# A change to a kernel

A Trainium2 kernel in raw Bass. Each change is traced through the code before it is run; then its result is given, and at the end why.

## The inputs

From the reference program:

~~~python
kernel_name = 'mk_xattn_ffn_d2_seqx_r8_39a107'
~~~

The reference program's inputs, by name, type and shape:

~~~text
x: float32 [64, 64, 256]
ctx_1024: float32 [64, 64, 128]
fside_BxSx2_0: float32 [64, 64, 2]
L0_xattn_Wq: float32 [256, 256]
L0_xattn_Wkv: float32 [128, 512]
L0_xattn_Wout: float32 [256, 256]
L0_xattn_bout: float32 [256]
L0_ffn_w_r: float32 [256]
L0_ffn_b_r: float32 []
L0_ffn_w1: float32 [256, 1024]
L0_ffn_b1: float32 [1024]
L0_ffn_w2: float32 [1024, 256]
L0_ffn_b2: float32 [256]
L1_xattn_Wq: float32 [256, 256]
L1_xattn_bq: float32 [256]
L1_xattn_Wk: float32 [128, 256]
L1_xattn_bk: float32 [256]
L1_xattn_Wv: float32 [128, 256]
L1_xattn_bv: float32 [256]
L1_xattn_Wkv_dca: float32 [128, 512]
L1_xattn_bkv_dca: float32 [512]
L1_xattn_qn_w: float32 [16]
L1_xattn_qn_b: float32 [16]
L1_xattn_kn_w: float32 [16]
L1_xattn_kn_b: float32 [16]
L1_xattn_kn_dca_w: float32 [16]
L1_xattn_kn_dca_b: float32 [16]
L1_xattn_Wo: float32 [256, 256]
L1_xattn_bo: float32 [256]
L1_ffn_gate_w: float32 [64, 256]
L1_ffn_wg: float32 [64, 256, 96]
L1_ffn_wu: float32 [64, 256, 96]
L1_ffn_wd: float32 [64, 96, 256]
~~~

## The kernel

This version passes the check below. Parts that the changes do not touch are left out, as marked.

~~~python
from contextlib import ExitStack
import numpy as np
import concourse.bass as bass
import concourse.mybir as mybir
F32 = mybir.dt.float32
U32 = mybir.dt.uint32
ALU = mybir.AluOpType
ACT = mybir.ActivationFunctionType
AX = mybir.AxisListType
P = 128
B, S, D = 64, 64, 256
C = 128
T = B * S
NT = T // P
KC = D // P
# ... lines 16 to 25 left out
FC = F // P
# ... lines 27 to 35 left out
E, TOPK, I, CAP = 64, 8, 96, 64
NP_E = E // 2
ROW = D + E
TAKEN = -3.0e38
NB_E = NP_E // 2
RING_E = 9
GOT_E = 6
GT = 4
# ... lines 44 to 103 left out
def first_attention(nc, ins, k, bank):
    with ExitStack() as stack:
# ... lines 106 to 137 left out
        b_turn, b_qk, b_pr, b_o, b_s = bank(0), bank(1), bank(2), bank(3), bank(4, 4)
        DEPTH = 5
        k.a_x1, k.a_raw1 = a_x1, a_raw1
        PARTS = len(x_in)
# ... lines 142 to 149 left out
        def sync(sp):
            def load_x(c):
                part = slice(c * NT // PARTS, (c + 1) * NT // PARTS)
# ... lines 153 to 359 left out
        def vector(dve):
            dve.wait_ge(a_const, 16 * len(consts))
            angles = ang[:, :].rearrange("p (m f) -> p m f", f=2)
            dve.tensor_tensor(angles, stretch(pos[:, :, :].rearrange("p t a -> p (t a)"), 2), spread(freq[:, :], 2 * NT),
                              ALU.mult).then_inc(a_angles, 1)
            dve.wait_ge(a_angles, 1)
            dve.tensor_scalar(whole[:, :], ang[:, :], 1.0 / TWO_PI, ROUND, ALU.mult, ALU.add).then_inc(a_angles, 1)
            dve.wait_ge(a_angles, 2)
            dve.tensor_scalar(whole[:, :], whole[:, :], ROUND, -TWO_PI, ALU.subtract, ALU.mult).then_inc(a_angles, 1)
            dve.wait_ge(a_angles, 3)
            dve.tensor_tensor(ang[:, :], ang[:, :], whole[:, :], ALU.add).then_inc(a_angles, 1)
            dve.wait_ge(a_angles, 4)
            dve.scalar_tensor_tensor(out=mirror[:, :], in0=ang[:, :], scalar=-1.0, in1=ang[:, :],
                                     op0=ALU.mult, op1=ALU.min).then_inc(a_angles, 1)
            dve.wait_ge(a_angles, 5)
            dve.tensor_scalar(mirror[:, :], mirror[:, :], float(np.pi / 2), None, ALU.add).then_inc(a_angles, 1)
# ... lines 376 to 383 left out
            def step(n, i, u, on):
                t, a, w, f = n, n - 2, n - 3, n - 4
                v = 1 - u
                if on[0]:
                    if later(t, 2):
                        dve.wait_ge(a_xnT, t - 1)
                    dve.tensor_scalar(xn[:, u, :], tile_of(k.xres, t), column_of(k.rstd, t), column_of(k.nmr, t),
                                      ALU.mult, ALU.add).then_inc(a_xn, 1)
# ... lines 392 to 400 left out
                if on[0]:
# ... lines 402 to 405 left out
                    for dst, src, table in ((part_a, heads, cos_t), (part_b, heads[:, :, :, ::-1], sin_t)):
                        here = table[:, t, :, :] if isinstance(t, int) else table[:, bass.ds(t, 1), :, :].rearrange("p a f e -> p (a f) e")
                        dve.tensor_tensor(dst[:, u, :].rearrange("p (h f e) -> p h f e", f=HD0 // 2, e=2), src,
                                          here.rearrange("p (a f) e -> p a f e", a=1).to_broadcast([P, 2 * H0, HD0 // 2, 2]),
                                          ALU.mult).then_inc(a_rope, 1)
                if on[4]:
                    dve.wait_ge(a_out, f + 1)
                    dve.wait_ge(a_bias, f + 1)
                    dve.tensor_tensor(tile_of(k.xres, f), b_turn[:, D:2 * D], tile_of(k.xres, f), ALU.add).then_inc(a_x1, 1)
# ... lines 415 to 421 left out
                if on[3]:
# ... lines 423 to 425 left out
                    dve.tensor_tensor(att[:, v, :].rearrange("p (n h d) -> p n h d", n=NHP0, h=2),
                                      o3[:, :, 0:2 * HD0].rearrange("p n (h d) -> p n h d", h=2),
                                      rcp[:, :].rearrange("p (n h a) -> p n h a", h=2, a=1).to_broadcast([P, NHP0, 2, HD0]),
                                      ALU.mult).then_inc(a_att, 1)
            return step
        return Stage(z.signals, sync=sync, gpsimd=gpsimd, tensor=tensor, scalar=scalar, vector=vector)
def kept_feed_forward(nc, ins, k, bank):
    with ExitStack() as stack:
# ... lines 434 to 437 left out
        k.same, k.earlier, k.slot = z.sb("same", [P, P]), z.sb("earlier", [P, P]), z.sb("slot", [P, 2 * KEEP])
# ... lines 439 to 452 left out
        hid = z.sb("f_hid", [P, 2, FC, P])
# ... lines 454 to 461 left out
        b_row, b_xs, b_pick, b_h, b_y, b_back = bank(4), bank(5), bank(6), [bank(7), bank(1)], bank(0), [bank(2), bank(3)]
        k.f_centred, k.f_raw, k.f_x2, k.f_xsTc, k.f_pickTc = f_centred, f_raw, f_x2, f_xsTc, f_pickTc
        def gpsimd(pool):
            pool.memset(pick[:, :, :, :], 0.0).then_inc(f_fill, 1)
            pool.wait_ge(k.loaded, 16 * len(k.later_loads))
            pool.tensor_tensor(k.vb_col[:, :], k.vb_cols[:, 0:KC], k.vb_cols[:, KC:2 * KC], ALU.add).then_inc(k.g_vbcol, 1)
# ... lines 468 to 470 left out
            while width:
# ... lines 472 to 474 left out
                pool.tensor_tensor(dst, src[:, :, 0:width], src[:, :, width:2 * width], ALU.add).then_inc(f_centre, 1)
# ... lines 476 to 478 left out
            pool.tensor_scalar(means, means, -1.0 / HD1, None, ALU.mult).then_inc(f_centre, 1)
            pool.wait_ge(f_centre, done + 1)
            pool.tensor_tensor(heads, heads, stretch(means, HD1), ALU.add).then_inc(f_centred, 1)
        def tensor(pe):
            pe.wait_ge(k.loaded, 16 * len(k.later_loads))
            def rank_rows(q, v):
# ... lines 485 to 487 left out
                for j in range(2):
                    mm = pe.transpose(b_row[:, j * P:(j + 1) * P], score[:, v, j:j + 1].to_broadcast([P, P]), k.ident[:, :])
                mm.then_inc(f_row, 1)
            def step(n, i, u, on, ranked=False):
# ... lines 492 to 495 left out
                def up(half):
                    if later(m, 1):
                        pe.wait_ge(f_gelu, FC * (m - 1) + 4 * half + 4)
                    for c in range(4 * half, 4 * half + 4):
                        for d in range(KC):
                            mm = pe.matmul(b_h[half][:, (c % 4) * P:(c % 4 + 1) * P], k.w1[:, d, c * P:(c + 1) * P],
                                           xs_t[:, u, d, :], start=(d == 0), stop=(d == KC - 1))
                    mm.then_inc(f_h, 1)
# ... lines 504 to 506 left out
                if on[3]:
# ... lines 508 to 510 left out
                    for j in range(2):
                        rows = slice(64 * j, 64 * j + 64)
                        mm = pe.matmul(b_back[j][:, 0:D], pick_t[rows, v, j, :], ys[rows, v, :], start=True, stop=True)
                        mm.then_inc(f_returned, 1)
                if on[2]:
                    up(1)
                if on[1]:
# ... lines 518 to 521 left out
                    for j in range(2):
                        for c in range(KC):
                            mm = pe.matmul(b_xs[:, c * P + j * 64:c * P + j * 64 + 64], xn[:, v, j, c * P:(c + 1) * P],
                                           pick[:, v, j, j * 64:j * 64 + 64], start=True, stop=True)
                    mm.then_inc(f_xsT, 1)
                    for j in range(2):
                        mm = pe.transpose(b_pick[:, j * P:(j + 1) * P], pick[:, v, j, :], k.ident[:, :])
                    mm.then_inc(f_pickT, 1)
                if on[2]:
# ... lines 531 to 534 left out
                    for c in range(FC):
                        if c % 4 == 0:
                            pe.wait_ge(f_gelu, FC * m + c + 4)
                        mm = pe.matmul(b_y[:, 0:D], hid[:, u, c, :], k.w2[:, c, :], start=(c == 0), stop=(c == FC - 1))
                    mm.then_inc(f_y, 1)
            return step, rank_rows
        def scalar(act):
            act.wait_ge(k.loaded, 16 * len(k.later_loads))
            def step(n, i, u, on):
                q, m = n - 1, n - 2
                v = 1 - u
                if on[2]:
                    if later(m, 2):
                        act.wait_ge(f_y, m - 1)
                    for c in range(FC):
                        if c % 4 == 0:
                            act.wait_ge(f_h, 2 * m + c // 4 + 1)
                        act.activation(hid[:, u, c, :], b_h[c // 4][:, (c % 4) * P:(c % 4 + 1) * P], ACT.Gelu_apprx_tanh,
                                       bias=k.b1[:, c:c + 1]).then_inc(f_gelu, 1)
                if on[1]:
                    act.wait_ge(f_xsT, q + 1)
                    if later(q, 2):
                        act.wait_ge(f_h, 2 * (q - 1))
                    act.activation(xs_t[:, v, :, :].rearrange("p c s -> p (c s)"), b_xs[:, 0:KC * P],
                                   ACT.Copy).then_inc(f_xsTc, 1)
                    act.wait_ge(f_pickT, q + 1)
                    if later(q, 2):
                        act.wait_ge(f_returned, 2 * (q - 1))
                    act.activation(pick_t[:, v, :, :].rearrange("p j s -> p (j s)"), b_pick[:, 0:2 * P],
                                   ACT.Copy).then_inc(f_pickTc, 1)
            return step
        def vector(dve):
            dve.wait_ge(f_fill, 1)
            dve.wait_ge(k.loaded, 16 * len(k.later_loads))
            def step(n, i, u, on):
                r, q, m, f = n, n - 1, n - 2, n - 3
                v = 1 - u
                if on[1]:
                    dve.wait_ge(f_row, q + 1)
                    for j in range(2):
# ... lines 575 to 578 left out
                        dve.scalar_tensor_tensor(out=junk2[:, j, :], in0=row, scalar=own, in1=k.same[:, :], op0=ALU.is_gt,
                                                 op1=ALU.mult, accum_out=above[:, v, j:j + 1]).then_inc(f_above_done, 1)
                        dve.wait_ge(f_above_done, t + 1)
                        dve.scalar_tensor_tensor(out=junk2[:, j, :], in0=row, scalar=own, in1=k.earlier[:, :], op0=ALU.is_equal,
                                                 op1=ALU.mult, accum_out=tied[:, v, j:j + 1]).then_inc(f_tied_done, 1)
                    if later(q, 2):
                        dve.wait_ge(f_pickT, q - 1)
                    for j in range(2):
                        t = 2 * q + j
                        dve.wait_ge(f_tied_done, t + 1)
                        dve.tensor_scalar(pick[:, v, j, j * 64:j * 64 + 64], k.slot[:, :], above[:, v, j:j + 1],
                                          tied[:, v, j:j + 1], ALU.subtract, ALU.is_equal).then_inc(f_pick_done, 1)
                if on[3]:
                    dve.wait_ge(f_returned, 2 * f + 2)
                    for j in range(2):
                        t = 2 * f + j
                        dve.tensor_tensor(tile_of(k.xres, t), b_back[j][:, 0:D], tile_of(k.xres, t), ALU.add).then_inc(f_x2, 1)
                if on[0]:
                    if later(r, 2):
                        dve.wait_ge(f_xsT, r - 1)
                    for j in range(2):
                        t = 2 * r + j
                        dve.tensor_scalar(xn[:, u, j, :], tile_of(k.xres, t), column_of(k.rstd, t), column_of(k.nmr, t),
                                          ALU.mult, ALU.add).then_inc(f_xn_done, 1)
# ... lines 603 to 615 left out
                if on[2]:
# ... lines 617 to 619 left out
                    dve.tensor_tensor(ys[:, u, :], b_y[:, 0:D], k.b2[:, :], ALU.add).then_inc(f_ys_done, 1)
            return step
        return Stage(z.signals, gpsimd=gpsimd, tensor=tensor, scalar=scalar, vector=vector)
def second_attention(nc, ins, k, bank):
    with ExitStack() as stack:
# ... lines 625 to 642 left out
        halves = z.sb("g_halves", [P, 2, NHP1, 4, HD1])
# ... lines 644 to 655 left out
        b_turn, b_qk, b_v, b_pr = bank(4), bank(5), bank(6), bank(7)
# ... lines 657 to 685 left out
        def gpsimd(pool):
# ... lines 687 to 692 left out
            for h in range(2):
                rows = slice(64 * h, 64 * h + 64)
                for kind in range(2):
                    w = 4 * HD1 + 2 * kind + h
                    for u in range(2):
                        ones = v_bd[rows, u, :, :, w:w + 1].rearrange("p b n a -> p (b n) a")
                        pool.tensor_scalar(ones, ones, k.kind[rows, kind:kind + 1], None, ALU.add).then_inc(g_fill, 1)
                pool.wait_ge(g_fill, 4 + 4 * (h + 1))
            pool.wait_ge(k.g_obias, 1)
            def step(n, i, u, on):
                t, tk, w = n, n - 1, n - 3
                v = 1 - u
                if on[0]:
                    pool.wait_ge(g_xn_s, t + 1)
                    pool.tensor_tensor(tile_of(k.xres, t), tile_of(k.xres, t), out_bias[:, :], ALU.add).then_inc(g_bias, 1)
                if on[1]:
# ... lines 709 to 711 left out
                    pool.tensor_tensor(
# ... lines 713 to 715 left out
                        ALU.mult).then_inc(g_kbd, 1)
                if on[3]:
# ... lines 718 to 720 left out
                    pool.tensor_tensor(att[:, v, :].rearrange("p (n w) -> p n w", n=NHP1),
                                       halves[:, v, :, 0:2, :].rearrange("p n w d -> p n (w d)"),
                                       halves[:, v, :, 2:4, :].rearrange("p n w d -> p n (w d)"), ALU.add).then_inc(g_att_s, 1)
# ... lines 724 to 829 left out
        def scalar(act):
# ... lines 831 to 836 left out
            def step(n, i, u, on, squared=False):
# ... lines 838 to 855 left out
                if on[0]:
# ... lines 857 to 859 left out
                    act.activation(xn_t[:, u, :, :].rearrange("p c q -> p (c q)"), b_turn[:, 0:D], ACT.Copy).then_inc(g_xnTc, 1)
                if on[3]:
                    exps(1)
                if on[4]:
# ... lines 864 to 866 left out
                    act.activation(att_t[:, u, :, :].rearrange("p c q -> p (c q)"), b_turn[:, 0:D], ACT.Copy).then_inc(g_attTc, 1)
# ... lines 868 to 879 left out
                if on[2]:
# ... lines 881 to 883 left out
                    for h in range(2):
                        rows = slice(64 * h, 64 * h + 64)
                        act.activation(v_bd[rows, u, :, :, 0:4 * HD1].rearrange("p b n (e f d) -> p f e (b n) d", e=2, f=2)[:, h],
                                       b_v[rows, :].rearrange("p (e m d) -> p e m d", e=2, d=HD1), ACT.Copy).then_inc(g_vc, 1)
            return step, square
        def vector(dve):
            dve.wait_ge(k.f_centred, 1)
            def head(n, i, u, on):
                t, tk = n, n - 1
                v = 1 - u
                if on[0]:
                    if later(t, 2):
                        dve.wait_ge(g_xnT, t - 1)
                    dve.tensor_scalar(xn[:, u, :], tile_of(k.xres, t), column_of(k.rstd, t), column_of(k.nmr, t),
                                      ALU.mult, ALU.add).then_inc(g_xn_s, 1)
                if on[1]:
                    dve.wait_ge(g_sq_s, tk + 1)
                    dve.tensor_reduce(var[:, v, :], sq[:, v, :].rearrange("p (h d) -> p h d", d=HD1), AX.X, ALU.add).then_inc(g_var_s, 1)
            def rest(n, i, u, on):
# ... lines 903 to 910 left out
                if on[1]:
# ... lines 912 to 914 left out
                    dve.tensor_tensor(hat[:, v, :].rearrange("p (h d) -> p h d", d=HD1), qk[:, v, :].rearrange("p (h d) -> p h d", d=HD1),
                                      stretch(hrstd[:, v, :], HD1), ALU.mult).then_inc(g_hat_s, 1)
                if on[2]:
                    if later(a, 2):
                        dve.wait_ge(g_prT, 2 * a - 2)
                    for kind, cols, count in kinds:
                        dve.wait_ge(g_top_s, 2 * a + kind + 1)
                        dve.tensor_tensor(su[:, :, cols], sc[:, :, cols], stretch(top[:, kind, :], count), ALU.subtract).then_inc(g_sub_s, 1)
                if on[4]:
                    dve.wait_ge(g_out, f + 1)
                    dve.wait_ge(g_bias, f + 1)
                    dve.tensor_tensor(tile_of(k.xres, f), b_turn[:, D:2 * D], tile_of(k.xres, f), ALU.add).then_inc(g_x3, 1)
# ... lines 927 to 933 left out
                if on[3]:
# ... lines 935 to 937 left out
                    dve.tensor_tensor(halves[:, v, :, :, :],
                                      o3[:, :, 0:4 * HD1].rearrange("p n (w d) -> p n w d", d=HD1),
                                      rcp[:, :, :].rearrange("p n (w a) -> p n w a", a=1).to_broadcast([P, NHP1, 4, HD1]),
                                      ALU.mult).then_inc(g_div, 1)
                if on[0]:
# ... lines 943 to 945 left out
                    dve.tensor_tensor(qk[:, u, :], b_qk[:, :], k.wcen[:, 4 * D:6 * D], ALU.add).then_inc(g_qk_s, 1)
# ... lines 947 to 951 left out
def route(nc, ins, k, bank, table):
    with ExitStack() as stack:
        z = Scope(nc, stack)
        row = z.sb("r_row", [P, NT // GT, GT, ROW])
        xn_t = z.sb("r_xn_t", [P, 2, GT, KC, P])
        best = z.sb("r_best", [P, 2, GT, TOPK])
        neg = z.sb("r_neg", [P, 2, GT])
        marked = z.sb("r_marked", [P, 2, GT, E])
        ex = z.sb("r_ex", [P, 2, GT, E])
        chosen = z.sb("r_chosen", [P, 2, GT, E])
        total, share = z.sb("r_total", [P, 2, GT]), z.sb("r_share", [P, 2, GT])
        vals = z.sb("r_vals", [P, 2, GT, E])
# ... lines 964 to 968 left out
        b_turn, b_log, b_vals = [bank(0), bank(1)], [bank(5), bank(6)], [bank(2), bank(3)]
        k.r_found = r_found
        groups = NT // GT
# ... lines 972 to 976 left out
        def sync(sp):
            sp.wait_ge(k.g_x3, NT)
            for g in range(groups):
                sp.wait_ge(r_xn, GT * (g + 1))
                sp.wait_ge(r_w, g + 1)
                for h in range(2):
                    sp.dma_start(rows_of(table, g, h), row[:, g, h::2, :]).then_inc(k.rows_set, 16)
                load_experts(sp, ins, k, g)
        def gpsimd(pool):
            for g in range(groups):
# ... lines 987 to 989 left out
                pool.tensor_tensor(row[:, g, :, D:ROW], chosen[:, v, :, :], stretch(share[:, v, :], E),
                                   ALU.mult).then_inc(r_w, 1)
        def tensor(pe):
            def step(n):
                g = n
                if g < groups:
                    if not g:
                        pe.wait_ge(k.g_sub_s, 2 * NT)
                    for j in range(GT):
                        pe.wait_ge(r_xn, GT * g + j + 1)
                        if j % 2 == 0 and g:
                            pe.wait_ge(r_xnTc, 2 * (g - 1) + j // 2 + 1)
                        for c in range(KC):
                            m = pe.transpose(b_turn[j // 2][:, ((j % 2) * KC + c) * P:((j % 2) * KC + c + 1) * P],
                                             row[:, g, j, c * P:(c + 1) * P], k.ident[:, :])
# ... lines 1005 to 1007 left out
                if 0 <= g < groups:
                    v = g % 2
                    pe.wait_ge(r_xnTc, 2 * g + 2)
                    if g >= 2:
                        pe.wait_ge(r_marked_s, GT * (g - 1))
                        pe.wait_ge(r_ex_s, GT * (g - 1))
                    for j in range(GT):
# ... lines 1015 to 1019 left out
                if 0 <= g < groups:
# ... lines 1021 to 1024 left out
                    for p in range(GT // 2):
                        m = pe.transpose(b_vals[v][:, p * P:(p + 1) * P],
                                         vals[:, v, 2 * p:2 * p + 2, :].rearrange("p j e -> p (j e)"), k.ident[:, :])
                    m.then_inc(r_valsT, 1)
            return step
        def scalar(act):
            def normalise(g):
                act.wait_ge(k.shifted, 1 + (EARLY_R_SUMS if tile_in(g, GT - 1) < EARLY_R else LATE_R_SUMS))
                for j in range(GT):
                    t = tile_in(g, j)
                    act.activation(row[:, g, j, 0:D], tile_of(k.xres, t), ACT.Identity, bias=column_of(k.nmr, t),
                                   scale=column_of(k.rstd, t)).then_inc(r_xn, 1)
            def step(n):
                g = n
                if g < groups:
                    for h in range(2):
                        act.wait_ge(r_xnT, 2 * g + h + 1)
                        act.activation(xn_t[:, g % 2, 2 * h:2 * h + 2, :, :].rearrange("p j c q -> p (j c q)"),
                                       b_turn[h][:, :], ACT.Copy).then_inc(r_xnTc, 1)
                if n + 1 < groups:
                    normalise(n + 1)
                g = n - 1
                if 0 <= g < groups:
                    v = g % 2
                    act.wait_ge(r_neg_s, g + 1)
                    act.wait_ge(r_log, g + 1)
                    act.wait_ge(r_marked_s, GT * (g + 1))
                    if g >= 2:
                        act.wait_ge(r_chosen_s, g - 1)
                    for j in range(GT):
                        act.activation(ex[:, v, j, :], b_log[v][:, j * E:(j + 1) * E], ACT.Exp,
                                       bias=neg[:, v, j:j + 1]).then_inc(r_ex_s, 1)
                g = n - 3
                if 0 <= g < groups:
                    act.wait_ge(r_valsT, g + 1)
                    act.activation(k.found[:, g * 2 * P:(g + 1) * 2 * P], b_vals[g % 2][:, 0:2 * P], ACT.Copy).then_inc(r_found, 1)
            return step, normalise
        def vector(dve):
            def step(n):
                g = n - 1
                if 0 <= g < groups:
                    v = g % 2
                    dve.wait_ge(r_log, g + 1)
                    for j in range(GT):
                        dve.max(best[:, v, j, :], b_log[v][:, j * E:(j + 1) * E]).then_inc(r_best_s, 1)
                    dve.wait_ge(r_best_s, GT * (g + 1))
                    if g >= 2:
                        dve.wait_ge(r_ex_s, GT * (g - 1))
                    dve.tensor_scalar(neg[:, v, :], best[:, v, :, 0], -1.0, None, ALU.mult).then_inc(r_neg_s, 1)
                    for j in range(GT):
                        dve.match_replace(marked[:, v, j, :], best[:, v, j, :], b_log[v][:, j * E:(j + 1) * E],
                                          TAKEN).then_inc(r_marked_s, 1)
                g = n - 2
                if 0 <= g < groups:
                    v = g % 2
                    dve.wait_ge(r_marked_s, GT * (g + 1))
                    if g >= 2:
                        dve.wait_ge(r_valsT, g - 1)
                        dve.wait_ge(r_w, g - 1)
                    dve.scalar_tensor_tensor(out=vals[:, v, :, :], in0=marked[:, v, :, :], scalar=TAKEN,
                                             in1=stretch(k.countdown[:, GT * g:GT * g + GT], E),
                                             op0=ALU.is_equal, op1=ALU.mult).then_inc(r_vals_s, 1)
                    dve.wait_ge(r_ex_s, GT * (g + 1))
                    dve.scalar_tensor_tensor(out=chosen[:, v, :, :], in0=marked[:, v, :, :], scalar=TAKEN,
                                             in1=ex[:, v, :, :], op0=ALU.is_equal, op1=ALU.mult).then_inc(r_chosen_s, 1)
                    dve.wait_ge(r_chosen_s, g + 1)
                    dve.tensor_reduce(total[:, v, :], chosen[:, v, :, :], AX.X, ALU.add).then_inc(r_total_s, 1)
                    dve.wait_ge(r_total_s, g + 1)
                    dve.reciprocal(share[:, v, :], total[:, v, :]).then_inc(r_share_s, 1)
            return step
        return Stage(z.signals, sync=sync, gpsimd=gpsimd, tensor=tensor, scalar=scalar, vector=vector)
def load_experts(sp, ins, k, n):
    wide, down = 4 * KC * 2 * I, 4 * D
    sp.dma_start(k.w_gu[:, n % RING_E, :, :, :].rearrange("p e c i -> p (e c i)"),
                 ins["experts_in"][:, n * wide:(n + 1) * wide]).then_inc(k.w_in[n % RING_E], 16)
    sp.dma_start(k.w_d[:, n % RING_E, :, :].rearrange("i e d -> i (e d)"),
                 ins["experts_out"][:, n * down:(n + 1) * down]).then_inc(k.w_in[n % RING_E], 16)
def fill_slots(nc, ins, k, bank, stack):
# ... lines 1103 to 1105 left out
    both = z.sb("s_both", [E, P])
# ... lines 1107 to 1123 left out
    def sync(sp):
        for n in range(NT // GT, RING_E):
            load_experts(sp, ins, k, n)
    def vector(dve):
        dve.wait_ge(k.r_found, NT // GT)
        first_of(dve, k.found[:, :], best, s_max, s_rep)
        dve.wait_ge(s_backc, 1)
        first_of(dve, both[:, :], first[:, 0, :], s_max2, s_rep2)
        dve.wait_ge(s_max2, rounds)
        dve.tensor_copy(first[:, 1, :], first[:, 0, :]).then_inc(s_dup, 1)
        dve.wait_ge(s_last, 1)
        for h in range(2):
            rows = slice(64 * h, 64 * h + 64)
            dve.tensor_copy(value[rows, :], bank(2)[rows, 0:E].rearrange("p (j e) -> p j e", e=2)[:, :, h]).then_inc(s_value_s, 1)
        dve.wait_ge(s_value_s, 2)
        dve.scalar_tensor_tensor(out=empty[:, :], in0=value[:, :], scalar=0.0, in1=k.row_number[:, :],
                                 op0=ALU.is_equal, op1=ALU.mult).then_inc(s_empty_s, 1)
        dve.tensor_scalar(name[:, :], value[:, :], -1.0, float(T), ALU.mult, ALU.add).then_inc(s_name_s, 1)
        dve.wait_ge(s_empty_s, 1)
        dve.wait_ge(s_name_s, 1)
        dve.tensor_tensor(k.token[:, :], empty[:, :], name[:, :], ALU.add).then_inc(s_token, 1)
        dve.wait_ge(s_token, 1)
        dve.scalar_tensor_tensor(out=k.move[:, :], in0=k.token[:, :], scalar=-1.0, in1=k.spare_row[:, :],
                                 op0=ALU.mult, op1=ALU.add).then_inc(s_move, 1)
        dve.wait_ge(s_move, 1)
    def tensor(pe):
        pe.wait_ge(s_max, rounds)
        pe.transpose(bank(0)[0:CAP, 0:P], best[:, :], k.ident[:, :]).then_inc(s_turn, 1)
        pe.wait_ge(s_turnc, 1)
        for h in range(2):
            m = pe.transpose(bank(1)[0:E, h * CAP:(h + 1) * CAP], best_t[:, h * E:(h + 1) * E], k.ident[0:CAP, 0:CAP])
        m.then_inc(s_back, 1)
        pe.wait_ge(s_dup, 1)
        pe.transpose(bank(2)[:, 0:E], first[:, :, :].rearrange("e a c -> e (a c)"), k.ident[0:E, 0:E]).then_inc(s_last, 1)
    def scalar(act):
        act.wait_ge(s_turn, 1)
        act.activation(best_t[:, :], bank(0)[0:CAP, 0:P], ACT.Copy).then_inc(s_turnc, 1)
        act.wait_ge(s_back, 1)
        act.activation(both[:, :], bank(1)[0:E, 0:P], ACT.Copy).then_inc(s_backc, 1)
    return Stage(z.signals, sync=sync, tensor=tensor, scalar=scalar, vector=vector)
def experts(nc, ins, k, bank, out, table):
    with ExitStack() as stack:
        z = Scope(nc, stack)
        idx = k.idx
        to = z.sb("e_to", [P, NB_E, 2], U32)
        got = z.sb("e_got", [P, GOT_E, 2, ROW])
        got_t = z.sb("e_got_t", [P, 2, 2, KC, P])
        twin = z.sb("e_twin", [P, 2, 2, 2, P])
        count, front = z.sb("e_count", [P, 2, 2, 2]), z.sb("e_front", [P, 2, 2])
        again = z.sb("e_again", [P, 2, 2])
        shift = z.sb("e_shift", [P, 2, 2])
        act_g = z.sb("e_act_g", [P, 2, 2, I])
        hid = z.sb("e_hid", [P, 2, 2, I])
        hid_t = z.sb("e_hid_t", [I, 2, 2, P])
        part = z.sb("e_part", [P, 2, 2, D])
        add = z.sb("e_add", [P, 2, 2, D])
        (e_idx_s, e_got0, e_got1, e_got2, e_got3, e_got4, e_got5, e_gotT, e_gotTc, e_row, e_twin_s, e_front_s, e_again_s, e_shift_s, e_to_s,
         e_gu, e_silu, e_hid_s, e_hidT, e_hidTc, e_y, e_part_s, e_sum, e_add_s, e_added
         ) = z.sems(
             "e_idx_s e_got0 e_got1 e_got2 e_got3 e_got4 e_got5 e_gotT e_gotTc e_row e_twin_s e_front_s e_again_s e_shift_s e_to_s "
             "e_gu e_silu e_hid_s e_hidT e_hidTc e_y e_part_s e_sum e_add_s e_added")
        got_in = [e_got0, e_got1, e_got2, e_got3, e_got4, e_got5]
        b_turn, b_row, b_gu, b_hid, b_y, b_sum = bank(0), bank(1), [bank(2), bank(3)], bank(4), bank(5), bank(6)
# ... lines 1187 to 1193 stand in the diff
            def gather(n, p):
                if n >= GOT_E:
                    pool.wait_ge(e_gotT, n - GOT_E + 1)
                    pool.wait_ge(e_hid_s, 4 * (n - GOT_E + 1))
                pool.indirect_dma_start(out=got[:, n % GOT_E, p, :], out_offset=None, in_=table[:, :],
                                        in_offset=bass.IndirectOffsetOnAxis(ap=idx[:, 2 * n + p:2 * n + p + 1], axis=0)
                                        ).then_inc(got_in[n % GOT_E], 16)
            pool.wait_ge(k.rows_set, 32 * (NT // GT))
            pool.wait_ge(k.pads, 16 * 4)
            pool.wait_ge(k.out_set, 16 * NT)
            pool.wait_ge(e_idx_s, 1)
            for n in range(GOT_E - 1):
                for p in range(2):
                    gather(n, p)
            for n in range(NB_E):
                pool.wait_ge(e_to_s, n + 1)
                pool.wait_ge(e_add_s, n + 1)
                if n:
                    pool.wait_ge(e_added, 32 * n)
                for p in range(2):
                    pool.indirect_dma_start(out=out[:, :], out_offset=bass.IndirectOffsetOnAxis(ap=to[:, n, p:p + 1], axis=0),
                                            in_=add[:, n % 2, p, :], in_offset=None, compute_op=ALU.add).then_inc(e_added, 16)
                for p in range(2):
                    if n + GOT_E - 1 < NB_E:
# ... lines 1218 to 1338 stand in the diff
def program(nc, ins, out, table):
    with ExitStack() as stack:
        z = Scope(nc, stack)
        psum = stack.enter_context(nc.psum_tensor("bank", [P, 8 * BANK], F32))
        def bank(first, count=1):
            return psum[:, first * BANK:(first + count) * BANK]
        k = Shared()
        k.out = out
        k.xres = z.sb("xres", [P, NT, D])
        k.raw = z.sb("raw", [P, NT, 6])
        k.mean2, k.apart, k.square = z.sb("mean2", [P, NT]), z.sb("apart", [P, NT]), z.sb("square", [P, NT])
        k.spread2, k.var, k.lnv = z.sb("spread2", [P, NT]), z.sb("var", [P, NT]), z.sb("lnv", [P, NT])
        k.rstd, k.nmr = z.sb("rstd", [P, NT]), z.sb("nmr", [P, NT])
        k.ident = z.sb("ident", [P, P])
        k.ln_eps = z.sb("ln_eps", [P, 1])
        k.zero = z.sb("zero", [P, ROW])
        k.vb_col, k.out_bias, k.head_eps = z.sb("g_vb_col", [P, KC]), z.sb("g_out_bias", [P, D]), z.sb("g_head_eps", [P, 1])
        k.wcen = z.sb("wcen", [P, 6 * D])
        k.wo1, k.wv1 = z.sb("wo1", [P, KC, D]), z.sb("wv1", [P, 2, 2, P])
        k.vb_cols, k.bo1 = z.sb("vb_cols", [P, 2 * KC]), z.sb("bo1", [P, D])
        k.norms, k.kind, k.head_mask1 = z.sb("norms", [P, 6]), z.sb("kind", [P, 2]), z.sb("head_mask1", [P, HR1])
        k.gate = z.sb("gate", [P, KC, E])
        k.countdown = z.sb("countdown", [P, NT])
        k.row_number, k.spare_row, k.second = z.sb("row_number", [P, NP_E]), z.sb("spare_row", [P, NP_E]), z.sb("second", [P, 1])
        k.token, k.move, k.idx = z.sb("token", [P, NP_E]), z.sb("move", [P, NP_E]), z.sb("e_idx", [P, NP_E], U32)
        own = Scope(nc, stack)
        k.loaded, k.zeroed, k.pads, k.out_set, k.rows_set = own.sems(
            "loaded zeroed pads out_set rows_set")
        early = Scope(nc, stack)
        k.summed, k.ln_done, k.scaled, k.shifted, k.g_vbcol, k.g_vbo, k.g_obias = early.sems(
            "summed ln_done scaled shifted g_vbcol g_vbo g_obias")
        ring = Scope(nc, stack, "right")
        k.w_in = ring.sems(" ".join(f"e_w{n}" for n in range(RING_E)))
        f = kept_feed_forward(nc, ins, k, bank)
        r = route(nc, ins, k, bank, table)
        a = first_attention(nc, ins, k, bank)
        g = second_attention(nc, ins, k, bank)
        k.w_gu, k.w_d = ring.sb("e_w_gu", [P, RING_E, 4, KC, 2 * I]), ring.sb("e_w_d", [I, RING_E, 4, D])
        k.found = ring.sb("found", [P, T // 2])
        s = fill_slots(nc, ins, k, bank, stack)
        keys = slice(4 * D + D, 6 * D)
        k.later_loads += [
            (k.wcen[:, 0:KC * D].rearrange("p (c n) -> p c n", c=KC), ins["L1_xattn_Wq"].rearrange("(c p) n -> p c n", p=P)),
            (k.wcen[:, 2 * D:3 * D], ins["main_k_w"]), (k.wcen[:, 3 * D:4 * D], ins["L1_xattn_Wkv_dca"][:, 0:D]),
            (k.wcen[:, 4 * D:5 * D], over_rows(ins["L1_xattn_bq"]))] + [
            (k.wcen[b * S + first:b * S + first + count, keys], over_rows(bias, count))
            for b in range(2) for first, count, bias in ((0, MAIN, ins["main_k_b"]), (MAIN, DCA, ins["L1_xattn_bkv_dca"][0:D]))] + [
# ... lines 1386 to 1391 left out
            (k.row_number[:, :], ins["row_number"]), (k.spare_row[:, :], ins["spare_row"]), (k.second[:, :], ins["second"])]
# ... lines 1393 to 1395 left out
        routing = NT // GT + 3
# ... lines 1397 to 1421 left out
        def _(pe):
# ... lines 1423 to 1433 left out
            for c in range(KC):
                m = pe.matmul(bank(0)[:, 0:D], k.vb_col[:, c:c + 1].to_broadcast([P, P]), k.wo1[:, c, :],
# ... lines 1436 to 1456 left out
        def _(act):
# ... lines 1458 to 1494 left out
            act.preload_act_table(ACT.Silu)
            s.scalar(act)
        @block.vector
        def _(dve):
# ... lines 1499 to 1513 left out
            dve.tensor_tensor(k.out_bias[:, :], bank(0)[:, 0:D], k.bo1[:, :], ALU.add).then_inc(k.g_obias, 1)
# ... lines 1515 to 1576 left out
def shape_constants():
# ... lines 1578 to 1581 left out
    return {
        "ident": np.eye(P, dtype=np.float32),
# ... lines 1584 to 1590 left out
        "second": (p >= CAP)[:, None].astype(np.float32),
# ... lines 1592 to 1597 left out
def lay_out(a):
# ... lines 1599 to 1604 left out
    for part, left, right in (("w", "L1_xattn_Wk", "L1_xattn_Wv"), ("b", "L1_xattn_bk", "L1_xattn_bv")):
        both = np.concatenate([np.asarray(laid.pop(left)), np.asarray(laid.pop(right))], axis=-1)
        heads = both.reshape(both.shape[:-1] + (H1, 2, HD1))
        for n, name in enumerate(("main_k_", "main_v_")):
            laid[name + part] = np.ascontiguousarray(heads[..., n, :]).reshape(both.shape[:-1] + (D,))
# ... lines 1610 to 1617 left out
    laid["experts_in"] = np.ascontiguousarray(
        gate_up.reshape(2, E, KC, P, I).transpose(3, 1, 2, 0, 4).reshape(P, E * KC * 2 * I))
# ... lines 1620 to 1635 left out
~~~

## The check

Each version is built for the chip and then run in the instruction-level simulator with its race detector on. The run must end, and the outputs must be finite and agree with the reference within bounds. A version can fail by a data race, a semaphore race, a deadlock, NaN or inf, wrong values, a read of memory that it has not written, or a refusal by the build. The simulator fills memory that was never written with NaN and refuses most reads of bytes that still belong to an earlier tile.

## Change 1, to the kernel above

~~~diff
--- before.py
+++ after.py
@@ -1187,7 +1187,7 @@
         halves = [slice(0, CAP), slice(CAP, P)]
         def sync(sp):
             for n in range(RING_E, NB_E):
-                sp.wait_ge(e_gu, n - RING_E + 1)
+                sp.wait_ge(e_gu, 2 * (n - RING_E + 1))
                 sp.wait_ge(e_y, n - RING_E + 1)
                 load_experts(sp, ins, k, n)
         def gpsimd(pool):
@@ -1218,121 +1218,158 @@
                         gather(n + GOT_E - 1, p)
             pool.wait_ge(e_added, 32 * NB_E)
         def tensor(pe):
-            for n in range(NB_E + 1):
-                v, w, m = n % 2, (n - 1) % 2, n - 1
-                if n < NB_E:
-                    pe.wait_ge(got_in[n % GOT_E], 32 * (n // GOT_E + 1))
-                    if n:
-                        pe.wait_ge(e_gotTc, n)
-                    for p in range(2):
-                        for c in range(KC):
-                            mm = pe.transpose(b_turn[:, (p * KC + c) * P:(p * KC + c + 1) * P],
-                                              got[:, n % GOT_E, p, c * P:(c + 1) * P], k.ident[:, :])
-                    mm.then_inc(e_gotT, 1)
-                    if n:
-                        pe.wait_ge(e_twin_s, 4 * n)
-                    for p in range(2):
-                        mm = pe.transpose(b_row[:, p * P:(p + 1) * P], k.token[:, 2 * n + p:2 * n + p + 1].to_broadcast([P, P]),
-                                          k.ident[:, :])
-                    mm.then_inc(e_row, 1)
+            def token_rows(n):
                 if n:
-                    pe.wait_ge(e_hidTc, n)
-                    if n >= 2:
-                        pe.wait_ge(e_part_s, n - 1)
-                    for p in range(2):
-                        for e in range(2):
-                            mm = pe.matmul(b_y[halves[e], p * D:(p + 1) * D], hid_t[:, w, p, halves[e]],
-                                           k.w_d[:, m % RING_E, 2 * p + e, :], start=True, stop=True)
-                    mm.then_inc(e_y, 1)
-                if n < NB_E:
+                    pe.wait_ge(e_twin_s, 4 * n)
+                for p in range(2):
+                    mm = pe.transpose(b_row[:, p * P:(p + 1) * P], k.token[:, 2 * n + p:2 * n + p + 1].to_broadcast([P, P]),
+                                      k.ident[:, :])
+                mm.then_inc(e_row, 1)
+            def gathered(n):
+                pe.wait_ge(got_in[n % GOT_E], 32 * (n // GOT_E + 1))
+                if n:
+                    pe.wait_ge(e_gotTc, n)
+                for p in range(2):
+                    for c in range(KC):
+                        mm = pe.transpose(b_turn[:, (p * KC + c) * P:(p * KC + c + 1) * P],
+                                          got[:, n % GOT_E, p, c * P:(c + 1) * P], k.ident[:, :])
+                mm.then_inc(e_gotT, 1)
+            def gate_and_up(n, p):
+                v = n % 2
+                if p == 0:
                     pe.wait_ge(e_gotTc, n + 1)
                     pe.wait_ge(k.w_in[n % RING_E], 32 * (n // RING_E + 1))
                     if n >= 2:
                         pe.wait_ge(e_hid_s, 4 * (n - 1))
+                for c in range(KC):
+                    for e in range(2):
+                        mm = pe.matmul(b_gu[v][halves[e], p * 2 * I:(p + 1) * 2 * I], got_t[:, v, p, c, halves[e]],
+                                       k.w_gu[:, n % RING_E, 2 * p + e, c, :], start=(c == 0), stop=(c == KC - 1))
+                mm.then_inc(e_gu, 1)
+            def back(m):
+                w = m % 2
+                pe.wait_ge(e_hidTc, m + 1)
+                if m:
+                    pe.wait_ge(e_part_s, m)
+                for p in range(2):
+                    for e in range(2):
+                        mm = pe.matmul(b_y[halves[e], p * D:(p + 1) * D], hid_t[:, w, p, halves[e]],
+                                       k.w_d[:, m % RING_E, 2 * p + e, :], start=True, stop=True)
+                mm.then_inc(e_y, 1)
+            def merged(m):
+                w = m % 2
+                pe.wait_ge(e_part_s, m + 1)
+                pe.wait_ge(e_twin_s, 4 * (m + 1))
+                if m:
+                    pe.wait_ge(e_add_s, m)
+                for p in range(2):
+                    for q in range(2):
+                        mm = pe.matmul(b_sum[:, p * D:(p + 1) * D], twin[:, w, q, p, :], part[:, w, q, :],
+                                       start=(q == 0), stop=(q == 1))
+                mm.then_inc(e_sum, 1)
+            def hidden(n):
+                v = n % 2
+                if n:
+                    pe.wait_ge(e_hidTc, n)
+                for p in range(2):
+                    pe.wait_ge(e_hid_s, 4 * n + 2 * p + 2)
+                    mm = pe.transpose(b_hid[0:I, p * P:(p + 1) * P], hid[:, v, p, :], k.ident[:, :])
+                mm.then_inc(e_hidT, 1)
+            token_rows(0)
+            gathered(0)
+            gate_and_up(0, 0)
+            gate_and_up(0, 1)
+            hidden(0)
+            for n in range(1, NB_E):
+                gathered(n)
+                back(n - 1)
+                gate_and_up(n, 0)
+                merged(n - 1)
+                gate_and_up(n, 1)
+                token_rows(n)
+                hidden(n)
+            back(NB_E - 1)
+            merged(NB_E - 1)
+        def scalar(act):
+            def turned(n):
+                act.wait_ge(e_gotT, n + 1)
+                if n >= 2:
+                    act.wait_ge(e_gu, 2 * (n - 1))
+                act.activation(got_t[:, n % 2, :, :, :].rearrange("p j c q -> p (j c q)"), b_turn[:, :], ACT.Copy).then_inc(e_gotTc, 1)
+            def gated(n, p):
+                v = n % 2
+                act.wait_ge(e_gu, 2 * n + p + 1)
+                if n >= 2:
+                    act.wait_ge(e_hid_s, 4 * (n - 1))
+                act.activation(act_g[:, v, p, :], b_gu[v][:, 2 * p * I:(2 * p + 1) * I], ACT.Silu).then_inc(e_silu, 1)
+            def to_add(m):
+                act.wait_ge(e_sum, m + 1)
+                if m >= 2:
+                    act.wait_ge(e_added, 32 * (m - 1))
+                act.activation(add[:, m % 2, :, :].rearrange("p j d -> p (j d)"), b_sum[:, :], ACT.Copy).then_inc(e_add_s, 1)
+            def hidden(n):
+                act.wait_ge(e_hidT, n + 1)
+                if n >= 2:
+                    act.wait_ge(e_y, n - 1)
+                act.activation(hid_t[:, n % 2, :, :].rearrange("i j q -> i (j q)"), b_hid[0:I, 0:2 * P], ACT.Copy).then_inc(e_hidTc, 1)
+            turned(0)
+            gated(0, 0)
+            gated(0, 1)
+            hidden(0)
+            for n in range(1, NB_E):
+                turned(n)
+                gated(n, 0)
+                gated(n, 1)
+                to_add(n - 1)
+                hidden(n)
+            to_add(NB_E - 1)
+        def vector(dve):
+            def matches(n):
+                v = n % 2
+                dve.wait_ge(e_row, n + 1)
+                if n >= 2:
+                    dve.wait_ge(e_sum, n - 1)
+                for q in range(2):
                     for p in range(2):
-                        for c in range(KC):
-                            for e in range(2):
-                                mm = pe.matmul(b_gu[v][halves[e], p * 2 * I:(p + 1) * 2 * I], got_t[:, v, p, c, halves[e]],
-                                               k.w_gu[:, n % RING_E, 2 * p + e, c, :], start=(c == 0), stop=(c == KC - 1))
-                    mm.then_inc(e_gu, 1)
-                if n:
-                    pe.wait_ge(e_part_s, n)
-                    pe.wait_ge(e_twin_s, 4 * n)
-                    if n >= 2:
-                        pe.wait_ge(e_add_s, n - 1)
-                    for p in range(2):
-                        for q in range(2):
-                            mm = pe.matmul(b_sum[:, p * D:(p + 1) * D], twin[:, w, q, p, :], part[:, w, q, :],
-                                           start=(q == 0), stop=(q == 1))
-                    mm.then_inc(e_sum, 1)
-                if n < NB_E:
-                    pe.wait_ge(e_hid_s, 4 * (n + 1))
-                    if n:
-                        pe.wait_ge(e_hidTc, n)
-                    for p in range(2):
-                        mm = pe.transpose(b_hid[0:I, p * P:(p + 1) * P], hid[:, v, p, :], k.ident[:, :])
-                    mm.then_inc(e_hidT, 1)
-        def scalar(act):
-            for n in range(NB_E + 1):
-                v, w, m = n % 2, (n - 1) % 2, n - 1
-                if n < NB_E:
-                    act.wait_ge(e_gotT, n + 1)
-                    if n >= 2:
-                        act.wait_ge(e_gu, n - 1)
-                    act.activation(got_t[:, v, :, :, :].rearrange("p j c q -> p (j c q)"), b_turn[:, :], ACT.Copy).then_inc(e_gotTc, 1)
-                    act.wait_ge(e_gu, n + 1)
-                    if n >= 2:
-                        act.wait_ge(e_hid_s, 4 * (n - 1))
-                    act.activation(act_g[:, v, :, :], b_gu[v][:, 0:4 * I].rearrange("p (j w i) -> p j w i", j=2, w=2)[:, :, 0, :],
-                                   ACT.Silu).then_inc(e_silu, 1)
-                if n:
-                    act.wait_ge(e_sum, n)
-                    if n >= 3:
-                        act.wait_ge(e_added, 32 * (n - 2))
-                    act.activation(add[:, w, :, :].rearrange("p j d -> p (j d)"), b_sum[:, :], ACT.Copy).then_inc(e_add_s, 1)
-                if n < NB_E:
-                    act.wait_ge(e_hidT, n + 1)
-                    if n >= 2:
-                        act.wait_ge(e_y, n - 1)
-                    act.activation(hid_t[:, v, :, :].rearrange("i j q -> i (j q)"), b_hid[0:I, 0:2 * P], ACT.Copy).then_inc(e_hidTc, 1)
-        def vector(dve):
+                        dve.tensor_scalar(twin[:, v, q, p, :], b_row[:, p * P:(p + 1) * P], k.token[:, 2 * n + q:2 * n + q + 1],
+                                          None, ALU.is_equal, ALU.add, accum_out=count[:, v, q, p:p + 1]).then_inc(e_twin_s, 1)
+                dve.wait_ge(e_twin_s, 4 * (n + 1))
+                for p in range(2):
+                    dve.tensor_scalar(front[:, v, p:p + 1], count[:, v, p, p:p + 1], -1.0, k.second[:, 0:1],
+                                      ALU.add, ALU.mult).then_inc(e_front_s, 1)
+                dve.wait_ge(e_front_s, 2 * (n + 1))
+                dve.tensor_copy(again[:, v, 0:1], front[:, v, 0:1]).then_inc(e_again_s, 1)
+                dve.tensor_scalar(again[:, v, 1:2], front[:, v, 1:2], count[:, v, 1, 0:1], 0.5, ALU.add, ALU.is_gt).then_inc(e_again_s, 1)
+                dve.wait_ge(e_again_s, 2 * (n + 1))
+                dve.tensor_tensor(shift[:, v, :], again[:, v, :], k.move[:, 2 * n:2 * n + 2], ALU.mult).then_inc(e_shift_s, 1)
+                dve.wait_ge(e_shift_s, n + 1)
+                dve.tensor_tensor(to[:, n, :], shift[:, v, :], k.token[:, 2 * n:2 * n + 2], ALU.add).then_inc(e_to_s, 1)
+            def hidden(n):
+                v = n % 2
+                if n >= 2:
+                    dve.wait_ge(e_hidT, n - 1)
+                for p in range(2):
+                    dve.wait_ge(e_silu, 2 * n + p + 1)
+                    for h in range(2):
+                        e = D + 2 * (2 * n + p) + h
+                        dve.scalar_tensor_tensor(out=hid[halves[h], v, p, :], in0=act_g[halves[h], v, p, :],
+                                                 scalar=got[halves[h], n % GOT_E, p, e:e + 1],
+                                                 in1=b_gu[v][halves[h], (2 * p + 1) * I:(2 * p + 2) * I],
+                                                 op0=ALU.mult, op1=ALU.mult).then_inc(e_hid_s, 1)
+            def parts(m):
+                dve.wait_ge(e_y, m + 1)
+                if m >= 2:
+                    dve.wait_ge(e_sum, m - 1)
+                dve.tensor_copy(part[:, m % 2, :, :].rearrange("p j d -> p (j d)"), b_y[:, :]).then_inc(e_part_s, 1)
             dve.tensor_copy(idx[:, :], k.token[:, :]).then_inc(e_idx_s, 1)
-            for n in range(NB_E + 1):
-                v, w, m = n % 2, (n - 1) % 2, n - 1
-                if n:
-                    dve.wait_ge(e_y, n)
-                    if n >= 3:
-                        dve.wait_ge(e_sum, n - 2)
-                    dve.tensor_copy(part[:, w, :, :].rearrange("p j d -> p (j d)"), b_y[:, :]).then_inc(e_part_s, 1)
-                if n < NB_E:
-                    dve.wait_ge(e_silu, n + 1)
-                    if n >= 2:
-                        dve.wait_ge(e_hidT, n - 1)
-                    for p in range(2):
-                        for h in range(2):
-                            e = D + 2 * (2 * n + p) + h
-                            dve.scalar_tensor_tensor(out=hid[halves[h], v, p, :], in0=act_g[halves[h], v, p, :],
-                                                     scalar=got[halves[h], n % GOT_E, p, e:e + 1],
-                                                     in1=b_gu[v][halves[h], (2 * p + 1) * I:(2 * p + 2) * I],
-                                                     op0=ALU.mult, op1=ALU.mult).then_inc(e_hid_s, 1)
-                    dve.wait_ge(e_row, n + 1)
-                    if n >= 2:
-                        dve.wait_ge(e_sum, n - 1)
-                    for q in range(2):
-                        for p in range(2):
-                            dve.tensor_scalar(twin[:, v, q, p, :], b_row[:, p * P:(p + 1) * P], k.token[:, 2 * n + q:2 * n + q + 1],
-                                              None, ALU.is_equal, ALU.add, accum_out=count[:, v, q, p:p + 1]).then_inc(e_twin_s, 1)
-                    dve.wait_ge(e_twin_s, 4 * (n + 1))
-                    for p in range(2):
-                        dve.tensor_scalar(front[:, v, p:p + 1], count[:, v, p, p:p + 1], -1.0, k.second[:, 0:1],
-                                          ALU.add, ALU.mult).then_inc(e_front_s, 1)
-                    dve.wait_ge(e_front_s, 2 * (n + 1))
-                    dve.tensor_copy(again[:, v, 0:1], front[:, v, 0:1]).then_inc(e_again_s, 1)
-                    dve.tensor_scalar(again[:, v, 1:2], front[:, v, 1:2], count[:, v, 1, 0:1], 0.5, ALU.add, ALU.is_gt).then_inc(e_again_s, 1)
-                    dve.wait_ge(e_again_s, 2 * (n + 1))
-                    dve.tensor_tensor(shift[:, v, :], again[:, v, :], k.move[:, 2 * n:2 * n + 2], ALU.mult).then_inc(e_shift_s, 1)
-                    dve.wait_ge(e_shift_s, n + 1)
-                    dve.tensor_tensor(to[:, n, :], shift[:, v, :], k.token[:, 2 * n:2 * n + 2], ALU.add).then_inc(e_to_s, 1)
+            dve.wait_ge(k.rows_set, 32 * (NT // GT))
+            matches(0)
+            hidden(0)
+            for n in range(1, NB_E):
+                parts(n - 1)
+                hidden(n)
+                matches(n)
+            parts(NB_E - 1)
         return Stage(z.signals, sync=sync, gpsimd=gpsimd, tensor=tensor, scalar=scalar, vector=vector)
 def over_rows(vector, rows=P):
     return vector.rearrange("(a d) -> a d", a=1).to_broadcast([rows, vector.shape[0]])
~~~

### Trace

1. The hunks, in order.
 - Sync: the weight-ring wait on `e_gu` becomes `2 * (n - RING_E + 1)`.
 - PE: the loop is split into `token_rows` (b_row, bank 1), `gathered` (b_turn, bank 0), `gate_and_up(n, p)` (b_gu, banks 2/3, `e_gu` now twice per n), `back` (b_y, bank 5), `merged` (b_sum, bank 6) and `hidden` (b_hid, bank 4, with `e_hid_s` waits per p).
 - ACT: `turned`, `gated(n, p)` (one Silu per p, `e_silu` twice per n), `to_add`, `hidden`.
 - DVE: `matches`, `hidden` (one `e_silu` wait per p), `parts`. `matches(0)` moves first, behind a new `rows_set` wait.

2. Sync ring. At n=9 the waits are `e_gu >= 2` and `e_y >= 1`. PE posts `e_gu` at 2n+1 and 2n+2, so 2 means both halves of n=0 have read `w_gu` slot 0, and `e_y` covers `w_d`. At n=15 (NB_E is 16) the wait is 14, meaning n=6 is done. The doubled count is right.

3. Does `token_rows(0)` read `k.token` before it is written? Formerly `got_in` stood before it, which followed `e_idx_s`. PE's last wait in `fill_slots` is `s_dup`, which precedes `s_token`. The printed ACT body ends with `s.scalar(act)` and `@block.vector` comes next, so the experts stage does not run in that block but in another one. `fill_slots` closes its DVE part with `dve.wait_ge(s_token, 1)` and `dve.wait_ge(s_move, 1)`. The block boundary itself is among the left-out lines. The printed shape points to a join of the engines there, so no fault is claimed.

4. `matches(0)` now writes `twin`, `count`, `front`, `again`, `shift` and `to` early. Those bytes may have been route's `row`, which DMAs read. All these DMAs raise `rows_set` by 16: 2 per group give `32 * (NT // GT)`, exactly the new DVE wait. The previously transitive order through the gathers is thus restored. `idx` is a persistent tensor.

5. Removed waits and buffer reuse.
 - `got_t` slot: `turned(2)` waits `e_gu >= 2`, both halves of n=0. `turned(15)` waits 28, n=13 done.
 - `b_gu` reuse across n: `gate_and_up(2, 0)` waits `e_hid_s >= 4`. All four DVE ops of n=0 have ended, and each followed its Silu.
 - `act_g`: `gated(2, p)` waits `e_hid_s >= 4`.
 - `hid`: DVE at n=2 waits `e_hidT >= 1`. PE reads `hid` p=0 at `e_hid_s >= 4n+2` and p=1 at `4n+4`, which matches two increments per p.
 - `hid_t`: ACT at n=2 waits `e_y >= 1`. `part`: m=2 waits `e_sum >= 1`. `twin`: n=2 waits `e_sum >= 1`. `add`: m=2 waits `e_added >= 32`.
 - `b_y` waits `e_part_s >= m`, `b_sum` waits `e_add_s >= m`, `b_row` waits `e_twin_s >= 4n`, `b_hid` waits `e_hidTc >= n`.
 All of these hold.

6. Deadlock? Trip n=1. PE runs gathered(1), back(0), which needs `e_hidTc` 1 from ACT hidden(0), then gate_and_up(1,0), then merged(0), which needs `e_part_s` 1. DVE parts(0) needs only `e_y` 1. ACT gated(1,0) and gated(1,1) need `e_gu` 3 and 4. The latter follows merged(0), which needs nothing from ACT at m=0. At m=1 `merged` needs `e_add_s` 1, from to_add(0), already earlier in ACT's order. PE hidden(1) needs `e_hid_s` 8, with DVE hidden(1) placed before matches(1), while `e_row` 2 comes from token_rows(1) before PE hidden(1). Last: back(15) needs `e_hidTc` 16, merged(15) needs `e_part_s` 16, to_add(15) needs `e_sum` 16. Pool at n gathers n+5 and needs `e_gotT` n and `e_hid_s` 4n, already met. No cycle appears.

7. Values and operands. `gated` reads columns 0:96 for p=0 and 192:288 for p=1, the gate columns of the old `j, w` view. The up columns are 96:192 and 288:384. All lie in one 512-column bank. The matmul order c then e alternates partitions 0:64 and 64:128, which are different quadrants, so each `start=(c == 0)` clears only its own. The start for p=1 clears bits of the finished p=0 group but no data, and nothing accumulates there afterwards. Values are intact if accesses do not collide.

8. Do PE and ACT meet in one bank within one n? At n=0, `gate_and_up(0, 0)` writes bank 2 columns 0:192 and raises `e_gu` to 1. ACT's `act.wait_ge(e_gu, 2 * n + p + 1)` is then met, and `gated(0, 0)` reads bank 2 columns 0:96 on all 128 partitions. PE goes straight to `gate_and_up(0, 1)`. Its waits sit inside `if p == 0:`, so with p=1 there is none, and it writes bank 2 columns 192:384 on all partitions. Nothing makes PE wait for `e_silu` 1. Two engines therefore access one bank and the same quadrants, unordered. The Trainium skill's PSUM page says that different addresses in the same bank and quadrant still collide, and that the hardware raises an error instead of stalling.

9. Could later trips be shielded by `merged(n - 1)`? At n=1 it waits `e_part_s` and `e_twin_s`, neither tied to ACT's read of bank 3. At n=8 it also waits `e_add_s >= 7`, from to_add(6), older than gated(8, 0). No trip is closed. DVE is exposed too: `hidden(n)` p=0 starts at `e_silu >= 2n+1` and reads b_gu columns 96:192, while PE may still write p=1, or ACT `gated(n, 1)` may read the same bank. Before the change all matmuls preceded the one `e_gu` increment, the single Silu followed, and DVE waited on that Silu, so each bank had one user at a time.

10. Does the passing code tolerate such sharing elsewhere? In `route`, ACT waits `r_marked_s >= GT * (g + 1)` before the Exp, although Exp reads only `b_log` and `neg`. That wait keeps ACT and DVE out of one bank. The feed-forward part places its two halves in separate banks 7 and 1. Waits in the printed stages are kept per bank, so bytes being disjoint is no close here.

11. Weighing. Counts, reuse and progress hold. The fault is the unordered bank sharing of step 8, first at n=0, where Silu starts as the second group of matmuls streams. The columns are disjoint, so a byte-level detector would let it through. A bank-level one reports it at once. The forecast is a PSUM bank conflict between the PE write of p=1 and the ACT read of p=0.

Verdict before the run: it fails with a data race (chance of passing: 27 in 100).

### Result

The version failed with a data race.

~~~text
PsumBankConflict: PSUM bank conflict (core 0): Activation READ(bank) and the earlier PE WRITE(bank) both use PSUM bank 2, partitions 0-31, and nothing orders them: the earlier instruction is PE instruction #5027 and engine Activation is only synchronized with PE instructions through #5024.
Prior Instruction I-5143 :  PE Matmult out=[dt.float32@bank_set+1216:[[4096, 64], [1, 192]]] in=[dt.float32@e_w_gu_set+960:[[13824, 128], [1, 192]], dt.float32@e_got_t_set+384:[[1024, 128], [1, 64]]] start_tensor_calc=False stop_tensor_calc=True tile_size=(128, 64) tile_position=(0, 0) 
Current Instruction I-5734 : ACT Activation wait:S[e_gu]>=1 out=[dt.float32@e_act_g_set:[[384, 128], [1, 96]]] in=[dt.float32@bank_set+1024:[[4096, 128], [1, 96]], 0, 1, 0] func=ActivationFunctionType.Silu  update:S[e_silu]++1
~~~

## Trying a fix

Step 8 found this fault: PE #5027 ends the p=1 group of gate_and_up(0, 1), columns 192:384 of bank 2, while ACT's Silu waits only for e_gu 1. A repair must give the halves separate banks; b_gu[p] does so, covering DVE too (step 9).

~~~diff
--- before.py
+++ after.py
@@ -1244,5 +1244,5 @@
                 for c in range(KC):
                     for e in range(2):
-                        mm = pe.matmul(b_gu[v][halves[e], p * 2 * I:(p + 1) * 2 * I], got_t[:, v, p, c, halves[e]],
+                        mm = pe.matmul(b_gu[p][halves[e], p * 2 * I:(p + 1) * 2 * I], got_t[:, v, p, c, halves[e]],
                                        k.w_gu[:, n % RING_E, 2 * p + e, c, :], start=(c == 0), stop=(c == KC - 1))
                 mm.then_inc(e_gu, 1)
@@ -1302,5 +1302,5 @@
                 if n >= 2:
                     act.wait_ge(e_hid_s, 4 * (n - 1))
-                act.activation(act_g[:, v, p, :], b_gu[v][:, 2 * p * I:(2 * p + 1) * I], ACT.Silu).then_inc(e_silu, 1)
+                act.activation(act_g[:, v, p, :], b_gu[p][:, 2 * p * I:(2 * p + 1) * I], ACT.Silu).then_inc(e_silu, 1)
             def to_add(m):
                 act.wait_ge(e_sum, m + 1)
@@ -1355,5 +1355,5 @@
                         dve.scalar_tensor_tensor(out=hid[halves[h], v, p, :], in0=act_g[halves[h], v, p, :],
                                                  scalar=got[halves[h], n % GOT_E, p, e:e + 1],
-                                                 in1=b_gu[v][halves[h], (2 * p + 1) * I:(2 * p + 2) * I],
+                                                 in1=b_gu[p][halves[h], (2 * p + 1) * I:(2 * p + 2) * I],
                                                  op0=ALU.mult, op1=ALU.mult).then_inc(e_hid_s, 1)
             def parts(m):
~~~

Bank 2 now serves p=0 and bank 3 serves p=1, so PE, ACT and DVE share neither while p=1 is in flight. The new risk is reuse at n+1 instead of n+2. PE hidden(n) already waits for e_hid_s 4n+4 before gate_and_up(n+1, 0), and each counted DVE instruction followed its Silu. No wait or count changes. What remains is a hidden fault at the left-out stage boundary. Chance of passing: 88 in 100.

The patched version passed the check.

The run confirms that one bank per half passes (not run on a chip). The patch cures the fault and adds no wait; reuse across trips now rests on PE's `hidden(n)`, which already stood there. The try's "must" is too strong: separate banks are one repair. A wait in `gate_and_up(n, 1)` for `e_hid_s >= 4 * n + 2` would also order PE after both reads of the p=0 half (not run). One phrase is off: #5027 does not end the p=1 group. Weight offset 960 is c=1, e=0, and the matmul for e=1 follows it. The untouched stage boundary is left out.

## Why change 1 failed

The deciding rule is the message's per-bank one, and the Trainium skill's PSUM page agrees: two engines that access one bank and quadrant at the same time collide even at disjoint columns. By that page a chip can be harmed too: when the accesses overlap, `PSUM_COLLISION` and mostly wrong data in the read (not run). The old kernel was protected by one `e_gu` increment after all matmuls and one Silu over both halves.

The trace in hindsight. The forecast was right. Step 8 decided it: same bank, same pair of engines, same trip as the message. Step 9's extra exposure, DVE on p=0 against PE or ACT on p=1, is absent from the patched version, since the halves no longer share a bank.

Step 6 is loose in "needs nothing from ACT at m=0": `merged(0)` waits `e_part_s` 1, which comes through `e_y` 1 and `back(0)` from ACT's `e_hidTc` 1. That increment is earlier in ACT's order, so the absence of a cycle stands.

Step 3 rested on the left-out block boundary, and step 10's "kept per bank" reaches over left-out waits. The result settles that bytes being disjoint does not satisfy the checker.

To carry over. When one semaphore increment per PSUM bank is split into one per half so that a reader can start early, check that the producer's next half lies in another bank or in other quadrants, or waits for every engine that reads the first half.
